# A change to a kernel

A Trainium2 kernel in raw Bass. Each change is traced through the code before it is run; then its result is given, and at the end why.

## The inputs

From the reference program:

~~~python
kernel_name = 'mk_flamingo_gated_d2_seqx_r8_b06e83'
~~~

The reference program's inputs, by name, type and shape:

~~~text
x: float32 [8, 256, 128]
ctx_1024: float32 [8, 512, 128]
g_xattn: float32 [2]
g_ffn: float32 [2]
L0_xattn_Wq: float32 [128, 128]
L0_xattn_bq: float32 [128]
L0_xattn_Wk: float32 [128, 128]
L0_xattn_bk: float32 [128]
L0_xattn_Wv: float32 [128, 128]
L0_xattn_bv: float32 [128]
L0_xattn_Wo: float32 [128, 128]
L0_xattn_bo: float32 [128]
L0_ffn_gate_w: float32 [8, 128]
L0_ffn_gate_b: float32 [8]
L0_ffn_w1: float32 [8, 512, 128]
L0_ffn_b1: float32 [8, 512]
L0_ffn_w2: float32 [8, 128, 512]
L0_ffn_b2: float32 [8, 128]
L1_xattn_sa_wq: float32 [128, 128]
L1_xattn_sa_bq: float32 [128]
L1_xattn_sa_wk: float32 [128, 128]
L1_xattn_sa_bk: float32 [128]
L1_xattn_sa_wv: float32 [128, 128]
L1_xattn_sa_bv: float32 [128]
L1_xattn_ln1_g: float32 [128]
L1_xattn_ln1_b: float32 [128]
L1_xattn_ca_wq: float32 [128, 128]
L1_xattn_ca_bq: float32 [128]
L1_xattn_ca_wk: float32 [128, 128]
L1_xattn_ca_bk: float32 [128]
L1_xattn_ca_wv: float32 [128, 128]
L1_xattn_ca_bv: float32 [128]
L1_xattn_ln2_g: float32 [128]
L1_xattn_ln2_b: float32 [128]
L1_xattn_fc1_w: float32 [128, 512]
L1_xattn_fc1_b: float32 [512]
L1_xattn_fc2_w: float32 [512, 128]
L1_xattn_fc2_b: float32 [128]
L1_xattn_ln3_g: float32 [128]
L1_xattn_ln3_b: float32 [128]
L1_ffn_g1: float32 [128]
L1_ffn_g2: float32 [128]
L1_ffn_wq: float32 [128, 128]
L1_ffn_wk: float32 [128, 32]
L1_ffn_wv: float32 [128, 32]
L1_ffn_wo: float32 [128, 128]
L1_ffn_gate: float32 [128, 4]
L1_ffn_w1: float32 [4, 128, 384]
L1_ffn_w2: float32 [4, 384, 128]
L1_ffn_w3: float32 [4, 128, 384]
~~~

## The kernel

This version passes the check below. Parts that the changes do not touch are left out, as marked.

~~~python
from contextlib import ExitStack
import numpy as np
import concourse.bass as bass
import concourse.mybir as mybir
from concourse.alu_op_type import AluOpType as ALU
F32 = mybir.dt.float32
BF16 = mybir.dt.bfloat16
ACT = mybir.ActivationFunctionType
AX = mybir.AxisListType
P = 128
D = 128
B = 8
SQ = 256
QT = SQ // P
SC = 512
HEADS = 16
HD = D // HEADS
PARTS = 3
ROWS = PARTS * PARTS * HD
MROW = ROWS
KROWS = MROW + PARTS
GH = 4
NG = HEADS // GH
VW = 32
SCALE = float(HD) ** -0.5
RING = 9
TWO_ONES = float(np.array(0x3F803F80, np.uint32).view(np.float32))
BIG = -1.0e30
E0, H0 = 8, 512
HALF = B // 2
GT = HALF * QT
TILE = 256
NT = HALF * SQ // TILE + E0 - 1
WRING = 4
WCOLS = 2 * H0 + H0 // P + D
E1, H1 = 4, 384
T1 = H1 // P
HF = 512
BLK = 512
NBLK = B * SQ // BLK
BT = BLK // P
EPS = 1e-5
EPS_RMS = 1.1920928955078125e-07
class Att:
    def __init__(self, name, keys, own_kv, rope, wo, tail):
        self.name, self.keys, self.own_kv, self.rope, self.wo, self.tail = name, keys, own_kv, rope, wo, tail
        self.kt = keys // P
        self.slots = HEADS * self.kt * SQ // 1024
        self.hps = HEADS // self.slots
        self.gs = self.slots // NG
        self.lead = 2 * self.gs + 1
        self.avs = self.kt // 2
    def units(self, s):
        return 1 if self.rope and s % self.gs else 2
ATTS = [
    Att("att0", SC, False, False, True, "gate"),
# ... lines 57 to 60 left out
N = len(ATTS) * B
RUNS = [(0, N)]
def att(n):
    return ATTS[n // B]
def run_of(n):
    return next((lo, hi) for lo, hi in RUNS if lo <= n < hi)
MISC_KINDS = ("xT", "q", "k", "v", "maxT", "ctx", "aT", "proj", "nT", "f.back", "f.nT", "m0.gate", "m0.rank",
              "m0.xT", "m0.down", "m1.gate", "m1.down")
E_KINDS = ("E", "m0.h", "f.h", "m1.h")
def post_items(n):
    a = att(n)
    if n < B and n % HALF == HALF - 1:
        return {4: [("ctx", n, 0)], 5: [("ctx", n, 1)], 6: [("aT", n, None)], 7: [("proj", n, None)],
                9: [("apply", n, None)], 10: [("nT", n, None)]}
    it = {6: [("ctx", n, 0)], 7: [("ctx", n, 1)], 15: [("nT", n, None)]}
    if a.wo:
        it[8] = [("aT", n, None)]
        it[10 if a.rope else 11] = [("proj", n, None)]
        it[12 if a.rope else 14] = [("apply", n, None)]
    else:
        it[8] = [("resid", n, None)]
        it[10] = [("center", n, None)]
        it[13] = [("apply", n, None)]
    return it
def s_units(n, s, u):
    out = [("S", n, (s, u))]
    a = att(n)
    gs = a.gs
    if u == a.units(s) - 1 and s % gs == gs - 1:
        out.append(("maxsplit", n, s // gs))
    return out
def s_plan(lo, hi):
    plan = {(n, s): [] for n in range(lo, hi) for s in range(att(n).slots)}
    plan[None] = []
    for n in range(lo, hi):
        a = att(n)
        for t in range(a.slots):
            at = t - a.lead
            if at >= 0:
                plan[(n, at)].append((n, t))
            elif n == lo:
                plan[None].append((n, t))
            else:
                p = att(n - 1)
# ... lines 105 to 108 left out
                else:
                    at = p.slots + at
                plan[(n - 1, at)].append((n, t))
    return plan
def ffn_items():
    it = {}
    def put(n, p, *steps):
        it.setdefault((n, p), []).extend(steps)
    for i in range(NBLK):
        n = 2 * B + 2 * i + 3
        put(n, 2, ("f.load", i, None))
        put(n, 5, ("f.h", i, 0))
        put(n, 6, ("f.h", i, 1))
        put(n, 12, ("f.down", i, None))
        put(n, 13, ("f.back", i, None))
        put(n, 14, ("f.stat", i, 0))
        put(n, 15, ("f.center", i, None))
        put(n + 1, 0, ("f.scale", i, None))
        put(n + 1, 2, ("f.gate", i, None))
        put(n + 1, 3, ("f.stat", i, 1))
        put(n + 1, 4, ("f.store", i, 0))
        put(n + 1, 5, ("f.again", i, None))
        put(n + 1, 6, ("f.stat", i, 2))
        put(n + 1, 7, ("f.store", i, 1))
        put(n + 1, 8, ("f.rms", i, None))
        put(n + 1, 11, ("f.nT", i, None))
        put(n + 1, 12, ("f.store", i, 2))
    for i in range(NBLK - 1):
        n = 3 * B + 2 * i + 3
        put(n, 3, ("m1.xload", i, None))
        if i < 2:
            put(n, 4, ("m1.load", i, None))
        put(n, 8, ("m1.gate", i, None))
        for k in range(5):
            put(n, 9 + k, ("m1.choose", i, k))
    return it
def moe0_items():
    it = {}
    def put(n, p, *steps):
        it.setdefault((n + p // 16, p % 16), []).extend(steps)
    put(0, 5, ("m0.const", 0, None))
    for k in range(2 * NT):
        put(1, 4 + 2 * k, ("m0.fill", k // NT, k % NT))
    for b in range(B):
        if b % HALF < HALF - 1:
            put(b + 2, 3, ("m0.gate", b, None))
            for k in range(3):
                put(b + 2, 5 + k, ("m0.choose", b, k))
            put(b + 2, 9, ("m0.rank", b, None))
    for g in range(B // HALF):
        last = HALF * g + HALF - 1
        n = last + 1
        put(n, 11, ("m0.gate", last, None))
        for k in range(3):
            put(n, 12, ("m0.choose", last, k))
        put(n, 13, ("m0.rank", last, None))
        for k in range(3):
            put(n, 14 + k, ("m0.plan", g, k))
        put(n, 16, ("m0.wload", g, 0))
        for j in range(GT):
            put(n, 16 + j // 2, ("m0.scatter", g, j))
        for k in range(1, WRING):
            put(n, 20, ("m0.wload", g, k))
        put(n, TILES_AT[g] - 2, ("m0.xload", g, 0), ("m0.xload", g, 1))
        for k in range(NT):
            p = TILES_AT[g] + k
            if k + WRING < NT:
                put(n, p + 3 + g, ("m0.wload", g, k + WRING))
            if k + 2 < NT:
                put(n, p + 1, ("m0.xload", g, k + 2))
        p = TILES_AT[g] + NT + 3
        m = B + HALF * g
        put(n, p, ("loadx", m, None))
        put(n, p + 1, ("loadx", m + 1, None))
        put(n, p + 2, ("xstat", m, None))
        put(n, p + 4, ("xapply", m, None))
        put(n, p + 5, ("xT", m, None), ("xstore", m, None))
        put(n, p + 6, ("q", m, None), ("qsplit", m, None), ("xstat", m + 1, None))
        put(n, p + 7, ("k", m, None), ("ksplit", m, 0))
        put(n, p + 8, ("qstore", m, None))
        put(n, p + 9, ("kstore", m, None))
    return it
def tile_items():
    it = {}
    for g in range(B // HALF):
        n = HALF * g + HALF
        for x in range(NT + 2):
            p = TILES_AT[g] + x
            it[(n + p // 16, p % 16)] = [(kind, g, x - lag) for lag, kind in ((1, "m0.h"), (2, "m0.down"), (0, "m0.xT"))
                                         if 0 <= x - lag < NT]
    return it
def expert_steps(k):
    def place(x):
        return x // (E1 * T1), (x // T1 % E1, x % T1)
    steps = []
    if 1 <= k <= NBLK * E1 * T1:
        steps.append(("m1.mul",) + place(k - 1))
    if k < NBLK * E1 * T1:
        steps.append(("m1.h",) + place(k))
    if k > T1 and k % T1 == 1:
        i, (e, _) = place(k - T1 - 1)
        steps.append(("m1.down", i, e))
        if e == E1 - 1:
            steps.append(("m1.store", i, None))
            if i + 2 < NBLK:
                steps.append(("m1.load", i + 2, None))
    return steps
def sends_near(n):
    return n < 2 * B and n % HALF == HALF - 1 and n > HALF
def sends_beside(n, arg):
    return n <= 2 * B - HALF + 1 and n % HALF == 1 and n > HALF and arg >= 2
def opens_half(n):
    return B <= n < 2 * B and n % HALF == 0
FFN_ITEMS = ffn_items()
TILES_AT = (24, 26)
MOE0_ITEMS = moe0_items()
TILE_ITEMS = tile_items()
QUARTERS = 4
QH = HEADS // QUARTERS
PARTS_AT = (0, 3, 7, 11)
WEIGHTS_AT = B + HALF - 1
def body(n, plan):
    a = att(n)
    lo, hi = run_of(n)
    items = {p: [] for p in range(16)}
    def put(p, *steps):
        items[p] += list(steps)
    put(1, ("maxT", n, 1))
    if n + 1 < hi:
        for hf in range(QUARTERS):
            put((3, 4, 7, 11)[hf] if opens_half(n + 1) else PARTS_AT[hf], ("loadqk", n + 1, hf))
    if n > lo:
        put(2, ("loadres", n - 1, None))
    put(4 if a.rope else 5, ("maxT", n, 2))
    put(8 if a.rope else 9, ("maxT", n, 3))
    if n + 1 < hi:
        put(13, ("maxT", n + 1, 0))
    if n + 2 < hi and not opens_half(n + 2):
        if n + 2 < 2 * B:
            put(0, ("xapply", n + 2, None))
            put(1, ("xT", n + 2, None))
            if n + 2 >= B:
                put(2, ("xstore", n + 2, None))
        long_k = att(n + 2).kt > 2
        put(2, ("q", n + 2, None), ("qsplit", n + 2, None))
        put(4, ("k", n + 2, None), ("ksplit", n + 2, 0))
        put(5, ("qstore", n + 2, None))
        if long_k:
            put(6, ("ksplit", n + 2, 1))
        put(10 if long_k else 9, ("kstore", n + 2, None))
    if n > lo:
        for p, st in post_items(n - 1).items():
            put(p, *st)
    if n + 1 < hi:
        put(12 if a.rope else 10, ("v", n + 1, None))
    if n + 3 < hi:
        if n + 3 < 2 * B and not (n + 3 >= B and (n + 3) % HALF < 2):
            put(8, ("loadx", n + 3, None))
            put(14, ("xstat", n + 3, None))
        if not B <= n + 3 < 2 * B:
            put(12, ("loadin", n + 3, None))
    for k in range(2):
        if 0 <= 2 * (n - WEIGHTS_AT) + k < 2 + 3 * E1:
            put((6, 12)[k], ("weights", n, 2 * (n - WEIGHTS_AT) + k))
    for p in range(16):
        put(p, *MOE0_ITEMS.get((n, p), ()))
        put(p, *FFN_ITEMS.get((n, p), ()))
    out = []
    per = 16 // a.slots
    for s in range(a.slots):
        ahead = [(m, t, u) for m, t in plan[(n, s)] for u in range(att(m).units(t))]
        units = [s_units(*x) for x in ahead]
        product = []
        if s >= a.gs:
            product = [("AV", n, (s // a.gs - 1, x)) for x in range(a.avs) if (x + 1) * a.gs // a.avs - 1 == s % a.gs]
        elif n > lo:
            p = att(n - 1)
# ... lines 286 to 303 left out
def weave(units, chunks):
    rest = chunks[1:]
    if not units:
        units = [[]]
    last, gaps = len(units) - 1, max(1, len(rest) - 1)
    out = list(chunks[0])
    for k, unit in enumerate(units):
        out += unit
        for i, chunk in enumerate(rest):
            if (2 * i * last + gaps) // (2 * gaps) == k:
                out += chunk
    return out
def project(n):
    steps = [("q", n, None), ("qsplit", n, None), ("k", n, None), ("ksplit", n, 0)]
    if att(n).kt > 2:
        steps.append(("ksplit", n, 1))
    return steps
def start_steps(plan):
    out = [("loadx", 0, None), ("loadin", 0, None), ("loadx", 1, None), ("loadin", 1, None)]
    out += [("k", 0, None), ("xstat", 0, None), ("ksplit", 0, 0), ("xapply", 0, None), ("xstat", 1, None)]
    out += [("xT", 0, None), ("q", 0, None), ("qsplit", 0, None), ("ksplit", 0, 1)]
    out += [("kstore", 0, None), ("qstore", 0, None)] + [("loadqk", 0, hf) for hf in range(QUARTERS)] + [("late", 0, None)]
    out += [("xapply", 1, None), ("xT", 1, None), ("v", 0, None)] + project(1) + [("tables", 0, None)]
    out += [("loadx", 2, None)]
    for k, (n, s) in enumerate(plan[None]):
        for u in range(2):
            out += s_units(n, s, u)
        if k == att(0).gs:
            out += [("maxT", 0, 0), ("qstore", 1, None), ("kstore", 1, None), ("loadin", 2, None)]
    return out + [("xstat", 2, None)]
def moe1_steps():
    n, last = N - 1, NBLK - 1
# ... lines 336 to 346 left out
def all_steps():
    out = []
    for lo, hi in RUNS:
        plan = s_plan(lo, hi)
        out += start_steps(plan)
        for n in range(lo, hi):
            out += body(n, plan)
    return out + moe1_steps()
STEPS = all_steps()
def count(kinds, last=lambda st: True):
    at = {}
    for st in STEPS:
        if st[0] in kinds and last(st):
            at[st] = len(at)
    return at
BANKS = 7
# ... lines 363 to 371 left out
        elif st[0] in MISC_KINDS:
# ... lines 373 to 381 left out
BANK = banks()
GROUP = count(("AV", "f.down"), lambda st: st[0] != "AV" or st[2][1] == att(st[1]).avs - 1)
def group(n, g):
    return GROUP[("AV", n, (g, att(n).avs - 1))]
def heads_half(n, h):
    return (("E", n, h // att(n).hps - 1), 1)
def ring_users():
    user = {}
    for st, c in RING_AT.items():
        if st[0] == "E":
            g = st[2] // att(st[1]).gs
            user[c] = ("av", group(st[1], g) + 1)
        elif st[0] == "f.h":
            user[c] = ("av", GROUP[("f.down", st[1], None)] + 1)
        else:
            user[c] = ("bank", ("m1.down", st[1], st[2][0]))
    return user
RING_AT = count(("E", "f.h", "m1.h"))
USER = ring_users()
IN_PER = {"att0": 16, "att1": 0, "att2": 32, "att3": 16}
OUT_PER = {"att0": 16, "att1": 32, "att2": 32, "att3": 32}
def in_count(n):
    return sum(IN_PER[att(m).name] for m in range(n % 2, n + 1, 2))
def out_count(n):
    return sum(OUT_PER[att(m).name] for m in range(n % 2, n + 1, 2))
def program(nc, dram, outs):
    es = ExitStack()
    with es:
        def sb(name, shape, dt=F32):
            return es.enter_context(nc.sbuf_tensor(name, shape, dt))
        def sem(name):
            return es.enter_context(nc.semaphore(name))
        def scratch(name, shape, dt=F32):
            return nc.dram_tensor(name, shape, dt, kind="Internal").ap()
        T = B * SQ
# ... lines 417 to 423 left out
        def k_parts(par, keys):
            flat = k_scr[par][0:PARTS * PARTS * P * keys]
            return flat.rearrange("(t p c) -> t p c", t=PARTS * PARTS, p=P)
        RES = {"att0": ("x", "x1"), "att1": ("z", "y1"), "att2": ("y1", "y2"), "att3": ("z4", "u")}
        NEXT = {"att1": "att2", "att2": "ffn", "att3": "moe1"}
        def batch_rows(name, b):
            return rows[name].rearrange("(b t p) d -> b p t d", p=P, t=QT)[b]
        def block_rows(name, i):
            return rows[name][i * BLK:(i + 1) * BLK, :].rearrange("(t p) d -> p t d", p=P)
        ps = es.enter_context(nc.psum_tensor("ps", [P, BANKS, 512], F32))
        av_ps = es.enter_context(nc.psum_tensor("av_ps", [P, 512], F32))
# ... lines 435 to 437 left out
        WI = {n: i for i, n in enumerate(("att0_q", "att0_k", "att0_v", "att0_o", "att1_q", "att1_k", "att1_v",
# ... lines 439 to 441 left out
        VI = {n: i for i, n in enumerate(("att0_bo", "att0_bv", "att1_bv", "att2_bv", "att1_g", "att1_b",
                                          "att2_g", "att2_b", "ffn_g", "ffn_b", "g1", "att3_g"))}
        cols = sb("cols", [P, 8])
        CI = {n: i for i, n in enumerate(("att0_q", "att0_k", "att1_q", "att1_k", "att2_q", "att2_k", "fc2_b"))}
# ... lines 446 to 448 left out
        GI = {"att0": 0, "ffn": 1, "moe0": 2, "moe1": 3}
# ... lines 450 to 470 left out
        def k_heads(keys):
            return Kst2[:, :, 0:HEADS * keys].rearrange("p a (h c) -> p a h c", h=HEADS)
# ... lines 473 to 475 left out
        OT = sb("OT", [P, 2, NG, SQ])
        xr = sb("xr", [P, 2, QT, D])
        xn = sb("xn", [P, QT, D])
        inT = sb("inT", [P, 2, SQ])
# ... lines 480 to 499 left out
        def norm_set(name, t):
            return {"stats": sb(f"{name}_stats", [P, t, 6]), "mv": sb(f"{name}_mv", [P, t, 2]),
                    "rin": sb(f"{name}_rin", [P, t]), "rstd": sb(f"{name}_rstd", [P, t])}
        LX, LA, LF = norm_set("lx", QT), norm_set("la", QT), norm_set("lf", BT)
        FB = sb("FB", [P, 6, BLK])
        def as_rows(buf):
            return buf.rearrange("p (t d) -> p t d", t=BT)
# ... lines 507 to 599 left out
        FIRST = 16 * 3
        VECS = 16
        LATE = 16 * 7
        W1 = 16 * (2 + 3 * E1)
        Y_EVEN, Y_ODD = (NT + 1) // 2, NT // 2
        def k_stores(n):
            return 16 * (PARTS * (n // 2 + 1) - (0 if n % 2 else PARTS - 1))
        def qk_loads(n):
            return 16 * (2 * (n // 2 + 1) + (0 if n % 2 else PARTS - 1))
        def bank(st):
            return ps[:, BANK[st][0], :]
        def filled(st):
            return bank_filled[BANK[st][0]]
        def drained(st):
            return bank_drained[BANK[st][0]]
        def uses(st):
            return BANK[st][1] + 1
        def wait_filled(eng, st):
            eng.wait_ge(filled(st), uses(st))
        def wait_drained(eng, st):
            eng.wait_ge(drained(st), uses(st))
        def m0_tile(g, k):
            return g * (Y_ODD if k % 2 else Y_EVEN) + k // 2
        def w_uses(g, k):
            return g * len(range(k % WRING, NT, WRING)) + k // WRING
        def f_stat(i, s):
            return 3 * i + s + 1
        block = es.enter_context(nc.Block())
        @block.sync
        def _(sp):
            def first(dst, src):
                sp.dma_start(dst, src).then_inc(first_loaded, 16)
            def late(dst, src):
                sp.dma_start(dst, src).then_inc(late_loaded, 16)
            def step(kind, n, arg):
                if kind in ("late", "loadx", "loadin", "qstore", "kstore", "loadqk", "maxT", "loadres", "nT", "weights", "xstore"):
                    att_step(kind, n, arg)
                elif kind == "m0.const":
                    sp.dma_start(m0c[:, :], dram["m0c"]).then_inc(m0c_loaded, 16)
                elif kind == "m0.fill":
                    sp.dma_start(xs_rows[n][arg * TILE:(arg + 1) * TILE, :], dram["blank"]).then_inc(blank_stored, 16)
                elif kind == "m0.xload":
                    if arg == 0:
                        sp.wait_ge(m0_sent, 16 * GT * (n + 1))
                    if m0_tile(n, arg):
                        prev = (n, arg - 2) if arg >= 2 else (n - 1, NT - 1 if (NT - 1) % 2 == arg else NT - 2)
                        wait_filled(sp, ("m0.xT",) + prev)
                    src = xs_rows[n][arg * TILE:(arg + 1) * TILE, :].rearrange("(t p) d -> p t d", p=P)
                    sp.dma_start(xs_in[:, arg % 2, :, :], src).then_inc(m0_xin[arg % 2], 16)
                elif kind == "m0.down":
                    wait_drained(sp, (kind, n, arg))
                    dst = ys_rows[n][arg * TILE:(arg + 1) * TILE, :].rearrange("(t p) d -> p t d", p=P)
                    sp.dma_start(dst, ys_out[:, arg % 2, :, :]).then_inc(m0_ystored[arg % 2], 16)
                elif kind == "f.load":
                    for m in (2 * B + 2 * n, 2 * B + 2 * n + 1):
                        sp.wait_ge(out_stored[m % 2], out_count(m))
                        sp.wait_ge(x_stored[m % 2], 16 * (B // 2))
                    if n:
                        sp.wait_ge(f_stored, 48 * n)
                    sp.dma_start(f_x, feat["ffn"][:, n * BLK:(n + 1) * BLK]).then_inc(f_loaded, 16)
                    sp.dma_start(f_res, block_rows("y2", n)).then_inc(f_loaded, 16)
                    sp.dma_start(f_res2, block_rows("x2", n)).then_inc(f_loaded, 16)
                elif kind == "f.store":
                    if arg == 0:
                        sp.wait_ge(f_stats, f_stat(n, 1))
                        sp.dma_start(block_rows("x3", n), f_res2).then_inc(f_stored, 16)
                    elif arg == 1:
                        sp.wait_ge(f_stats, f_stat(n, 2))
                        sp.dma_start(block_rows("z4", n), f_res).then_inc(f_stored, 16)
                    else:
                        wait_drained(sp, ("f.nT", n, None))
                        sp.dma_start(feat["att3"][:, n * BLK:(n + 1) * BLK], fT).then_inc(f_stored, 16)
                elif kind == "m1.xload":
                    for m in (3 * B + 2 * n, 3 * B + 2 * n + 1):
                        sp.wait_ge(out_stored[m % 2], out_count(m))
                    if n < 2:
                        sp.wait_ge(f_stored, 48 * NBLK)
                    else:
                        sp.wait_ge(q_split, N)
                        sp.wait_ge(k_split, N)
                    sp.dma_start(m1_x[n], feat["moe1"][:, n * BLK:(n + 1) * BLK]).then_inc(m1_xin[n], 16)
                elif kind == "m1.load":
                    par = n % 2
                    if n < 2:
                        sp.wait_ge(f_stored, 48 * NBLK)
                    else:
                        sp.wait_ge(m1_stored[par], 16 * (n // 2))
                    for m in (3 * B + 2 * n, 3 * B + 2 * n + 1):
                        sp.wait_ge(out_stored[m % 2], out_count(m))
                    sp.dma_start(m1_res[par], block_rows("u", n)).then_inc(m1_loaded[par], 16)
                    sp.dma_start(m1_res2[par], block_rows("x3", n)).then_inc(m1_loaded[par], 16)
                elif kind == "m1.store":
                    sp.wait_ge(m1_made, n + 1)
                    sp.dma_start(block_rows("out", n), m1_res2[n % 2]).then_inc(m1_stored[n % 2], 16)
            def att_step(kind, n, arg):
# ... lines 695 to 703 left out
                elif kind == "weights":
# ... lines 705 to 709 left out
                    else:
                        k = arg - 2
                        dst, src = ((w1_1, "w1_1"), (w3_1, "w3_1"), (w2_1, "w2_1"))[k // E1]
                        sp.dma_start(dst[:, k % E1], dram[src][:, k % E1]).then_inc(w1_loaded, 16)
                elif kind == "loadx":
                    if n >= 2:
                        sp.wait_ge(x_normed, n - 1)
# ... lines 717 to 725 left out
                elif kind == "loadin":
# ... lines 727 to 732 left out
                    if a.name != "att0":
                        src = feat[a.name].rearrange("p (b c) -> b p c", c=SQ)
                        sp.dma_start(inT[:, par, :], src[b]).then_inc(in_loaded[par], 16)
                    if not a.own_kv:
                        sp.dma_start(ctxT[:, par, :], dram["ctxT"][b]).then_inc(in_loaded[par], 16)
                elif kind == "qstore":
                    sp.wait_ge(q_split, n + 1)
                    if n >= 2:
# ... lines 741 to 743 left out
                    for t in range(PARTS):
                        src = qp[:, t, :].unsqueeze(1).to_broadcast([P, PARTS, SQ])
                        sp.dma_start(dst[:, t, :, :], src).then_inc(q_stored[par], 16)
                elif kind == "kstore":
                    sp.wait_ge(k_split, n + 1)
                    dst = k_parts(par, a.keys).rearrange("(r t) p c -> p r t c", r=PARTS)
# ... lines 750 to 775 left out
                elif kind == "nT":
# ... lines 777 to 781 left out
                    if a.name in NEXT:
                        dst = feat[NEXT[a.name]].rearrange("p (b c) -> b p c", c=SQ)
                        sp.dma_start(dst[b], nT[:, :]).then_inc(out_stored[par], 16)
            att_step("loadx", 0, None)
            first(ident[:, :], dram["ident"])
            first(wts[:, 0:4, :], dram["wts"][0:4].rearrange("w p d -> p w d"))
            first(cols[:, :], dram["cols"])
            att_step("loadin", 0, None)
            att_step("loadx", 1, None)
            att_step("loadin", 1, None)
            sp.dma_start(Kst[MROW:MROW + PARTS, :, :, :].bitcast(F32).rearrange("p a h c -> p (a h c)"), dram["ones"]) \
# ... lines 793 to 803 left out
        def _(po):
            made = [0]
            def counted(instruction):
                made[0] += 1
                instruction.then_inc(pool_made, 1)
            def settled():
                po.wait_ge(pool_made, made[0])
# ... lines 811 to 813 left out
            def split(src, parts, r, c0, c1, sem_in, need):
                po.wait_ge(sem_in, need)
                counted(po.tensor_copy(parts[:, 0, c0:c1], src[:, c0:c1]))
                settled()
                counted(po.tensor_tensor(r[:, c0:c1], src[:, c0:c1], parts[:, 0, c0:c1], ALU.subtract))
                settled()
                counted(po.tensor_copy(parts[:, 1, c0:c1], r[:, c0:c1]))
                settled()
                return po.tensor_tensor(parts[:, 2, c0:c1], r[:, c0:c1], parts[:, 1, c0:c1], ALU.subtract)
            def rsqrt(L, t, rms):
                mv, rin, rstd = L["mv"], L["rin"], L["rstd"]
                if rms:
                    counted(po.tensor_tensor(rin[:, 0:t], mv[:, 0:t, 0], mv[:, 0:t, 0], ALU.mult))
                    settled()
                    counted(po.tensor_tensor(rin[:, 0:t], rin[:, 0:t], mv[:, 0:t, 1], ALU.add))
                    settled()
                    counted(po.tensor_tensor(rin[:, 0:t], rin[:, 0:t], epss[:, 1, 0:t], ALU.add))
                else:
                    counted(po.tensor_tensor(rin[:, 0:t], mv[:, 0:t, 1], epss[:, 0, 0:t], ALU.add))
                settled()
                return po.tensor_tensor(rstd[:, 0:t], rin[:, 0:t], nhalf[:, 0:t], ALU.pow)
            def step(kind, n, arg):
                if kind == "qsplit" and n and not sends_near(n):
                    po.wait_ge(q_split, n)
                    po.wait_ge(q_stored[1 - n % 2], 48 * ((n + 1) // 2))
                    split(qf, qp, rq, 0, SQ, q_ready, n + 1).then_inc(q_split, 1)
                elif kind == "ksplit" and not sends_near(n):
                    po.wait_ge(k_split, n)
                    if n >= 1:
                        po.wait_ge(k_stored[1 - n % 2], k_stores(n - 1))
                    last = split(kf, kp, rk, SQ * arg, SQ * arg + SQ, k_ready, n + 1)
                    if arg == att(n).kt // 2 - 1:
                        last.then_inc(k_split, 1)
                    else:
                        counted(last)
                elif kind == "maxsplit" and not sends_beside(n, arg):
                    a, g = att(n), NG * n + arg
                    last_slot = (arg + 1) * a.gs - 1
                    po.wait_ge(max_split, g)
                    wait_drained(po, ("S", n, (last_slot, a.units(last_slot) - 1)))
                    if g >= 4:
# ... lines 855 to 864 left out
                    po.tensor_tensor(dst[:, :, 2, :], r3, dst[:, :, 1, :], ALU.subtract).then_inc(max_split, 1)
                elif kind == "xstat":
                    po.wait_ge(x_rstd, n)
                    po.wait_ge(x_stats, n + 1)
# ... lines 869 to 873 left out
                elif kind == "f.stat":
                    po.wait_ge(f_rstd, f_stat(n, arg) - 1)
                    po.wait_ge(f_stats, f_stat(n, arg))
                    rsqrt(LF, BT, arg == 2).then_inc(f_rstd, 1)
                elif kind == "m0.wload":
                    po.wait_ge(m0_planned, 2 * n + 1)
                    if arg >= WRING:
# ... lines 881 to 884 left out
                    po.indirect_dma_start(out=w_0[:, arg % WRING, :], out_offset=None, in_=dram["w_0"], in_offset=index) \
                        .then_inc(m0_win[arg % WRING], 16)
                elif kind == "m0.scatter":
                    po.wait_ge(m0_planned, 2 * n + 2)
                    po.wait_ge(blank_stored, 16 * 2 * NT)
                    index = bass.IndirectOffsetOnAxis(ap=ypos[:, n, arg:arg + 1], axis=0)
                    po.indirect_dma_start(out=xs_rows[n], out_offset=index, in_=zg[:, arg, :], in_offset=None) \
                        .then_inc(m0_sent, 16)
                elif kind == "loadx" and n >= B:
                    par, g = n % 2, (n - B) // HALF
                    po.wait_ge(m0_ystored[0], 16 * Y_EVEN * (g + 1))
# ... lines 896 to 908 left out
        def _(act):
# ... lines 910 to 913 left out
            def prob_free(st):
                if RING_AT[st] >= RING:
                    which, need = USER[RING_AT[st] - RING]
                    if which == "av":
                        act.wait_ge(av_filled, need)
                    else:
                        act.wait_ge(filled(need), uses(need))
            def step(kind, n, arg):
                st = (kind, n, arg)
                if kind == "E":
                    a = att(n)
                    prob_free(st)
                    w = SQ + P if a.rope else 2 * SQ
                    for half in range(2):
                        x = (st, half)
# ... lines 929 to 934 left out
                elif kind == "tables":
                    act.wait_ge(tables_loaded, 16 * 3)
                    act.activation(tg[:, :], gates[:, :], ACT.Tanh)
                    act.activation(maskb[:, :, :], mask_f, ACT.Copy).then_inc(tables_made, 1)
                elif kind == "xT":
                    act.wait_ge(filled(st), uses(st))
                    act.activation(inT[:, n % 2, :], bank(st)[:, 0:SQ], ACT.Copy).then_inc(drained(st), 1)
                elif kind == "q" and not att(n).rope:
                    act.wait_ge(filled(st), uses(st))
                    if n >= 1:
# ... lines 945 to 949 left out
                    act.sem_inc(drained(st), 1)
                elif kind == "k" and not att(n).rope:
                    keys = att(n).keys
                    act.wait_ge(filled(st), uses(st))
# ... lines 954 to 977 left out
                elif kind == "m0.gate" and n == 0:
                    act.wait_ge(m0c_loaded, 16)
                    act.activation(below[:, :], below_f, ACT.Copy).then_inc(below_made, 1)
                elif kind == "m0.xT":
                    act.wait_ge(filled(st), uses(st))
                    if arg >= 2:
# ... lines 984 to 1024 left out
        def _(ve):
# ... lines 1026 to 1029 left out
            def stats_of(L, src, t):
                ve.drain()
                for i in range(t):
                    ve.bn_stats(L["stats"][:, i, :], src[:, i, :])
                ve.drain()
                for i in range(t):
                    last = ve.bn_aggr(L["mv"][:, i, :], L["stats"][:, i, :])
                return last
            def apply_norm(L, dst, src, t):
                for i in range(t):
                    last = ve.tensor_scalar(dst[:, i, :], src[:, i, :], L["mv"][:, i, 0:1], L["rstd"][:, i:i + 1],
                                            ALU.subtract, ALU.mult)
                return last
            def center_gain(L, dst, src, gain, t):
                for i in range(t):
                    ve.scalar_tensor_tensor(out=dst[:, i, :], in0=src[:, i, :], scalar=L["mv"][:, i, 0:1],
                                            in1=vecs[:, VI[gain], :], op0=ALU.subtract, op1=ALU.mult)
            def scale_shift(L, dst, src, shift, t):
                for i in range(t):
                    last = ve.scalar_tensor_tensor(out=dst[:, i, :], in0=src[:, i, :], scalar=L["rstd"][:, i:i + 1],
                                                   in1=vecs[:, VI[shift], :], op0=ALU.mult, op1=ALU.add)
                return last
            def scale_rms(L, dst, src, gain, t):
                for i in range(t):
                    last = ve.scalar_tensor_tensor(out=dst[:, i, :], in0=src[:, i, :], scalar=L["rstd"][:, i:i + 1],
                                                   in1=vecs[:, VI[gain], :], op0=ALU.mult, op1=ALU.mult)
                return last
            def over(v, t):
                return vecs[:, VI[v], :].unsqueeze(1).to_broadcast([P, t, D])
            def split(src, parts, r, cs, sem_in, need):
                ve.wait_ge(sem_in, need)
                ve.tensor_copy(parts[:, 0, cs], src[:, cs])
                ve.drain()
                ve.tensor_tensor(r[:, cs], src[:, cs], parts[:, 0, cs], ALU.subtract)
                ve.drain()
                ve.tensor_copy(parts[:, 1, cs], r[:, cs])
                ve.drain()
                return ve.tensor_tensor(parts[:, 2, cs], r[:, cs], parts[:, 1, cs], ALU.subtract)
            def gate_of(name):
                return tg[:, GI[name]:GI[name] + 1]
# ... lines 1070 to 1086 left out
            def step(kind, n, arg):
                if kind[0:3] == "m0.":
                    moe0_step(kind, n, arg)
                elif kind[0:2] == "f.":
                    ffn_step(kind, n, arg)
                elif kind[0:3] == "m1.":
                    moe1_step(kind, n, arg)
                else:
                    att_step(kind, n, arg)
            def att_step(kind, n, arg):
                st, a, par = (kind, n, arg), att(n), n % 2
                if kind == "S":
# ... lines 1099 to 1103 left out
                    if a.kt == 4:
                        h = s
                        ve.tensor_reduce(nmax[:, g, u, h % GH:h % GH + 1], bank(st), AX.X, ALU.max,
                                         negate=True).then_inc(drained(st), 1)
                    elif a.rope:
                        k = s % a.gs * a.units(0) + u
                        dst = nmax[:, g, 1, 2 * k - 2:2 * k] if k else nmax[:, g, 0, :]
                        ve.tensor_reduce(dst, bank(st).rearrange("p (h k) -> p h k", h=2 if k else GH), AX.X,
                                         ALU.max, negate=True).then_inc(drained(st), 1)
                    else:
                        h = 2 * s + u
                        ve.tensor_reduce(nmax[:, g, :, h % GH:h % GH + 1],
                                         bank(st).rearrange("p (t k) -> p t k", t=QT), AX.X, ALU.max,
                                         negate=True).then_inc(drained(st), 1)
                elif kind == "xstat":
                    ve.wait_ge(x_loaded[par], 16 * (n // 2 + 1))
                    if n >= B:
                        ve.wait_ge(y_back[par], 16 * QT * ((n - B) // 2 + 1))
                        ve.scalar_tensor_tensor(out=xr[:, par, :, :], in0=yg[:, par, :, :], scalar=gate_of("moe0"),
                                                in1=xr[:, par, :, :], op0=ALU.mult, op1=ALU.add)
                    stats_of(LX, xr[:, par, :, :], QT).then_inc(x_stats, 1)
                elif kind == "xapply":
                    ve.drain()
                    ve.wait_ge(x_rstd, n + 1)
                    if n:
                        wait_filled(ve, ("xT", n - 1, None))
                    if n > B:
                        ve.wait_ge(z_stored, 16 * (n - B))
                    apply_norm(LX, xn, xr[:, par, :, :], QT).then_inc(x_normed, 1)
                elif kind == "tables":
                    ve.wait_ge(tables_made, 1)
                elif kind == "qsplit" and n == 0:
                    split(qf, qp, rq, slice(0, SQ), q_ready, 1).then_inc(q_split, 1)
                elif kind == "qstore" and sends_near(n):
                    ve.wait_ge(q_split, n)
                    ve.wait_ge(q_stored[1 - par], 48 * ((n + 1) // 2))
                    split(qf, qp, rq, slice(0, SQ), q_ready, n + 1).then_inc(q_split, 1)
                elif kind == "kstore" and sends_near(n):
                    ve.wait_ge(k_split, n)
                    ve.wait_ge(k_stored[1 - par], k_stores(n - 1))
                    split(kf, kp, rk, slice(0, a.keys), k_ready, n + 1).then_inc(k_split, 1)
                elif kind == "maxsplit" and sends_beside(n, arg):
                    g = NG * n + arg
                    ve.wait_ge(max_split, g)
                    ve.wait_ge(rows_landed[arg % 2], 16 * (g // 2) - 16)
                    src = nmax[:, arg, :, :]
                    r3 = mres[:, 0, :].rearrange("p (a b) -> p a b", a=QT)
                    dst = mparts[:, arg, :, :, :]
                    ve.drain()
                    ve.tensor_copy(dst[:, :, 0, :], src)
                    ve.drain()
                    ve.tensor_tensor(r3, src, dst[:, :, 0, :], ALU.subtract)
# ... lines 1156 to 1158 left out
                    ve.tensor_tensor(dst[:, :, 2, :], r3, dst[:, :, 1, :], ALU.subtract).then_inc(max_split, 1)
                elif kind in ("q", "k") and a.rope:
                    first = 0 if kind == "q" else 2
                    dst, ready, done = (qf, q_ready, q_split) if kind == "q" else (kf, k_ready, k_split)
# ... lines 1163 to 1170 left out
                elif kind == "v":
# ... lines 1172 to 1178 left out
                    for t in range(a.kt):
                        if a.rope:
                            last = ve.tensor_copy(dst[:, t], src[:, t])
                        else:
# ... lines 1183 to 1233 left out
            def moe0_step(kind, n, arg):
# ... lines 1235 to 1248 left out
                elif kind == "m0.rank":
# ... lines 1250 to 1265 left out
                    ve.tensor_reduce(rank[:, j:j + QT], got, AX.X, ALU.add)
                elif kind == "m0.plan":
                    ve.drain()
                    if arg == 0:
# ... lines 1270 to 1341 left out
                    def wide(v):
                        return v[:, :].unsqueeze(2).to_broadcast(bc)
# ... lines 1344 to 1396 left out
        def _(pe):
            pe.wait_ge(consts_made, 1)
            def step(kind, n, arg):
                st = (kind, n, arg)
                if st in BANK:
                    bank_free(st)
                if kind[0:3] == "m0.":
                    moe0_step(kind, n, arg)
                elif kind[0:2] == "f.":
                    ffn_step(kind, n, arg)
                elif kind[0:3] == "m1.":
                    moe1_step(kind, n, arg)
                else:
                    att_step(kind, n, arg)
            def bank_free(x):
                if BANK[x][1]:
                    pe.wait_ge(drained(x), BANK[x][1])
            def turn(dst, src, tiles):
                for t in range(tiles):
                    last = pe.transpose(dst[:, t * P:t * P + P], src(t), ident[:, :])
                return last
            def att_step(kind, n, arg):
                st, a, par = (kind, n, arg), att(n), n % 2
                Ks = k_heads(a.keys)
                if kind == "S":
# ... lines 1422 to 1424 left out
                    if a.kt == 4:
                        last = pe.matmul(bank(st), Qst[0:ROWS, par, s, u * P:u * P + P], Ks[0:ROWS, par, s, :],
                                         start=True, stop=True)
                    elif a.rope:
                        g, k = s // a.gs, s % a.gs * a.units(0) + u
                        heads, t, w = (range(2 * k - 2, 2 * k), 1, SQ) if k else (range(GH), 0, P)
# ... lines 1431 to 1442 left out
                elif kind == "E":
# ... lines 1444 to 1448 left out
                    for half in range(2):
                        x = (st, half)
                        bank_free(x)
                        for u in range(2):
                            h, t = arg * a.hps + (2 * half + u) // a.kt, (2 * half + u) % a.kt
                            o = bank(x)[:, u * SQ:(u + 1) * SQ]
                            if a.rope and t == 1:
                                o = bank(x)[:, u * SQ:u * SQ + P]
                                pe.matmul(o, Ks[0:KROWS, par, h, P:SQ], Qst[0:KROWS, par, h, P:SQ], start=True,
# ... lines 1458 to 1460 left out
                            last = pe.matmul(o, Ks[0:KROWS, par, h, t * P:t * P + P], Qst[0:KROWS, par, h, :],
                                             start=True, stop=not a.rope)
                            if a.rope:
                                last = pe.matmul(o[:, 0:P], identb[:, :], maskb[:, 1, :], start=False, stop=True)
                        last.then_inc(filled(x), 1)
                elif kind == "AV":
# ... lines 1467 to 1471 left out
                    for t in range(t0 * a.kt // a.avs, (t0 + 1) * a.kt // a.avs):
                        for hh in range(GH):
                            h = GH * g + hh
                            place, off = RING_AT[("E", n, h // a.hps)] % RING, (h % a.hps) * a.kt + t
                            w = P if a.rope and t == 1 else SQ
                            last = pe.matmul(av_ps[VW * hh:VW * hh + VW, SQ - w:SQ], Vx[:, par, t, h, :],
                                             prob[:, place, off * SQ:off * SQ + w], start=(t == 0),
                                             stop=(t == a.kt - 1))
                    if t0 == a.avs - 1:
                        last.then_inc(av_filled, 1)
                elif kind == "tables":
                    pe.wait_ge(tables_made, 1)
                elif kind == "xT":
                    pe.wait_ge(x_normed, n + 1)
                    turn(bank(st), lambda t: xn[:, t, :], QT).then_inc(filled(st), 1)
                elif kind in ("q", "k"):
                    if kind == "q" or n == 0:
                        pe.wait_ge(in_loaded[par], in_count(n))
                    if ("xT", n, None) in BANK and kind == "q":
                        wait_drained(pe, ("xT", n, None))
                    if kind == "q" or a.own_kv:
                        src, w = inT[:, par, :], SQ
                    else:
                        src, w = ctxT[:, par, 0:a.keys], a.keys
                    last = pe.matmul(bank(st)[:, 0:w], wts[:, WI[f"{a.name}_{kind}"], :], src, start=True, stop=True)
                    if a.rope:
                        last = pe.matmul(bank(st)[:, w:2 * w], wts[:, WI[f"{a.name}_{kind}s"], :], src, start=True,
                                         stop=True)
                    last.then_inc(filled(st), 1)
                elif kind == "v":
                    kv = inT if a.own_kv else ctxT
                    for t in range(a.kt):
                        last = pe.matmul(bank(st)[:, t * D:t * D + D], kv[:, par, t * P:t * P + P],
                                         wts[:, WI[a.name + "_v"], :], start=True, stop=True)
                    last.then_inc(filled(st), 1)
                elif kind == "maxT":
                    pe.wait_ge(max_split, NG * n + arg + 1)
# ... lines 1509 to 1529 left out
            def moe0_step(kind, n, arg):
# ... lines 1531 to 1539 left out
                elif kind == "m0.rank":
# ... lines 1541 to 1548 left out
                    pe.matmul(total, onesb[:, :], ohb[:, 1, :], start=False, stop=True).then_inc(filled(st), 1)
                elif kind == "m0.xT":
                    pe.wait_ge(m0_xin[arg % 2], 16 * (m0_tile(n, arg) + 1))
                    turn(bank(st), lambda t: xs_in[:, arg % 2, t, :], QT).then_inc(filled(st), 1)
                elif kind == "m0.h":
                    pe.wait_ge(m0_win[arg % WRING], 16 * (w_uses(n, arg) + 1))
                    wait_drained(pe, ("m0.xT", n, arg))
                    for half in range(2):
                        x = (st, half)
# ... lines 1558 to 1625 left out
def kernel(**inputs):
# ... lines 1627 to 1681 left out
    dram = {n: nc.dram_tensor(f"in_{n}", v.shape, mybir.dt.from_np(v.dtype), kind="ExternalInput").ap()
            for n, v in host.items()}
    out = nc.dram_tensor("out", (B * SQ, D), F32, kind="ExternalOutput").ap()
# ... lines 1685 to 1688 left out
~~~

## The check

Each version is built for the chip and then run in the instruction-level simulator with its race detector on. The run must end, and the outputs must be finite and agree with the reference within bounds. A version can fail by a data race, a semaphore race, a deadlock, NaN or inf, wrong values, a read of memory that it has not written, or a refusal by the build. The simulator fills memory that was never written with NaN and refuses most reads of bytes that still belong to an earlier tile. The race detector takes semaphore waits and drains, with what follows from them, as order. Queue order serves between TensorE's matmuls and transposes, except in the row-tile case below; on another engine it does not order a compute instruction's write after an earlier compute instruction's read, whatever the distance. It also counts as data races, when nothing orders them, two engines on one PSUM bank and 32-partition quadrant, reads included; two matmuls from different row tiles of one tiling mode into one bank and quadrant; and two Pool instructions in which different Q7 cores both read or both write the same 16 partitions, the cores being counted from each operand's start partition. A wait on an engine's compute instruction covers its earlier compute instructions. Most reads of SBUF or PSUM bytes last written under another tensor's name are refused, padding included.

## Change 1, to the kernel above

~~~diff
--- before.py
+++ after.py
@@ -163,12 +163,12 @@
             put(n, 12, ("m0.choose", last, k))
         put(n, 13, ("m0.rank", last, None))
         for k in range(3):
-            put(n, 14 + k, ("m0.plan", g, k))
-        put(n, 16, ("m0.wload", g, 0))
+            put(n, 13, ("m0.plan", g, k))
+        put(n, 14, ("m0.wload", g, 0))
         for j in range(GT):
-            put(n, 16 + j // 2, ("m0.scatter", g, j))
+            put(n, 14 + j // 2, ("m0.scatter", g, j))
         for k in range(1, WRING):
-            put(n, 20, ("m0.wload", g, k))
+            put(n, 18, ("m0.wload", g, k))
         put(n, TILES_AT[g] - 2, ("m0.xload", g, 0), ("m0.xload", g, 1))
         for k in range(NT):
             p = TILES_AT[g] + k
@@ -183,10 +183,9 @@
         put(n, p + 2, ("xstat", m, None))
         put(n, p + 4, ("xapply", m, None))
         put(n, p + 5, ("xT", m, None), ("xstore", m, None))
-        put(n, p + 6, ("q", m, None), ("qsplit", m, None), ("xstat", m + 1, None))
-        put(n, p + 7, ("k", m, None), ("ksplit", m, 0))
-        put(n, p + 8, ("qstore", m, None))
-        put(n, p + 9, ("kstore", m, None))
+        put(n, p + 6, ("k", m, None), ("ksplit", m, 0), ("q", m, None), ("qsplit", m, None))
+        put(n, p + 7, ("xstat", m + 1, None))
+        put(n, p + 8, ("qstore", m, None), ("kstore", m, None))
     return it
 def tile_items():
     it = {}
@@ -213,14 +212,16 @@
             if i + 2 < NBLK:
                 steps.append(("m1.load", i + 2, None))
     return steps
+def plans(n):
+    return 0 < n <= B and n % HALF == 0
 def sends_near(n):
     return n < 2 * B and n % HALF == HALF - 1 and n > HALF
 def sends_beside(n, arg):
-    return n <= 2 * B - HALF + 1 and n % HALF == 1 and n > HALF and arg >= 2
+    return HALF < n < 2 * B - HALF and (n % HALF == 1 and arg >= 1 or n % HALF == HALF - 1 and arg == 0)
 def opens_half(n):
     return B <= n < 2 * B and n % HALF == 0
 FFN_ITEMS = ffn_items()
-TILES_AT = (24, 26)
+TILES_AT = (26, 26)
 MOE0_ITEMS = moe0_items()
 TILE_ITEMS = tile_items()
 QUARTERS = 4
@@ -260,11 +261,11 @@
         for p, st in post_items(n - 1).items():
             put(p, *st)
     if n + 1 < hi:
-        put(12 if a.rope else 10, ("v", n + 1, None))
+        put(12 if a.rope or plans(n) else 10, ("v", n + 1, None))
     if n + 3 < hi:
         if n + 3 < 2 * B and not (n + 3 >= B and (n + 3) % HALF < 2):
-            put(8, ("loadx", n + 3, None))
-            put(14, ("xstat", n + 3, None))
+            put(5 if plans(n) else 8, ("loadx", n + 3, None))
+            put(11 if plans(n) else 14, ("xstat", n + 3, None))
         if not B <= n + 3 < 2 * B:
             put(12, ("loadin", n + 3, None))
     for k in range(2):
@@ -833,7 +834,7 @@
                 settled()
                 return po.tensor_tensor(rstd[:, 0:t], rin[:, 0:t], nhalf[:, 0:t], ALU.pow)
             def step(kind, n, arg):
-                if kind == "qsplit" and n and not sends_near(n):
+                if kind == "qsplit" and n and not (sends_near(n) or opens_half(n)):
                     po.wait_ge(q_split, n)
                     po.wait_ge(q_stored[1 - n % 2], 48 * ((n + 1) // 2))
                     split(qf, qp, rq, 0, SQ, q_ready, n + 1).then_inc(q_split, 1)
@@ -1134,7 +1135,7 @@
                     ve.wait_ge(tables_made, 1)
                 elif kind == "qsplit" and n == 0:
                     split(qf, qp, rq, slice(0, SQ), q_ready, 1).then_inc(q_split, 1)
-                elif kind == "qstore" and sends_near(n):
+                elif kind == "qstore" and (sends_near(n) or opens_half(n)):
                     ve.wait_ge(q_split, n)
                     ve.wait_ge(q_stored[1 - par], 48 * ((n + 1) // 2))
                     split(qf, qp, rq, slice(0, SQ), q_ready, n + 1).then_inc(q_split, 1)
~~~

### Trace

1. The diff, in order.
- `moe0_items`: the three `m0.plan` steps go to place 13, `m0.wload` 0 and the scatters to 14 on, the other ring loads to 18.
- Same function: `("k", m)`, `("ksplit", m, 0)` now precede `("q", m)`, `("qsplit", m)` at p+6. `xstat` m+1 goes to p+7, and both stores to p+8.
- New `plans(n)` is true for n = 4 and 8. `sends_beside` gets a new set (n = 5, 9 with arg >= 1; n = 7, 11 with arg 0).
- `TILES_AT` becomes (26, 26).
- `body`: `v`, `loadx` and `xstat` move in bodies 4 and 8.
- Pool `qsplit` excludes n = 8 and 12; Vector does that split at `qstore`. It touches qf, qp, rq, `q_split`, `q_stored`.

2. Plan moves. In body 4 the order is `nT` 3 at place 10, `m0.gate` 3 at 11, choose at 12, rank then three plans at 13. `put(n, 13, ("m0.rank"...))` is written before the plan loop, so Vector still sees rank first. `m0.plan` opens with `ve.drain()`. Pool's `wload` waits `m0_planned, 2 * n + 1` and the scatter waits `2 * n + 2`, so consumers are held wherever they are placed. The inside of the plan is left out.

3. Scatter and blanks. GT = 4*2 = 8, so scatters sit at 14..17. `blank_stored, 16 * 2 * NT` with NT = 4+8-1 = 11 needs 22 fills. They are issued from (1, 4) at every second place to 1 + 46//16 = body 3. Sync issues them without a wait, so the Pool wait is met.

4. Tiles. With g = 0 the tiles run from 26 to 26+12 = 38. `m0.xload` 0 and 1 are at 24, after the scatters at 17, and are guarded by `m0_sent`. Refill `wload` k+4 is at p+3, while `m0.down` k is at p+2. The loads of batch 8 start at p = 26+11+3 = 40, that is body 6 place 8. They wait on `m0_ystored`. This order holds.

5. Moved `loadx` and `xstat`. In body 4, `loadx` 7 needs `x_normed` >= 6. `xapply` 5, the sixth, is in body 3 place 0. `xstat` 7 at place 11 follows `xapply` 6 at place 0, so LX is free. For body 8, `loadx` 11 needs `x_normed` >= 10, met by `xapply` 9 in body 7. `xstat` 9 at 47 (body 6 place 15) follows `xapply` 8 at 44. No stale LX arises. The middle of `loadx` is left out.

6. `sends_beside`. For n = 5, arg 1: g = 21, and Vector waits `max_split` >= 21 and `rows_landed[1]` >= 16*10-16 = 144, nine landings of odd g, the last being g = 17, which used the same `mparts[:, 1]`. For n = 7, arg 0: g = 28, wait 208 = 13 landings, the last g = 24. `mres[:, 0, :]` passes between Pool and Vector under `max_split`. The counts fit. Can the two engines block each other? Pool at g waits `max_split` >= g, which the earlier Vector step supplies in step order, so no cycle appears.

7. The q split on Vector, n = 8. `ve.wait_ge(q_split, 8)` covers the split of 7, itself on Vector because `sends_near(7)` holds. `q_stored[1]` >= 48*4 = 192 equals four stores (1, 3, 5, 7), so qp is free. `q_ready` >= 9 covers qf. Pool's next split, n = 9, waits `q_split` >= 9, raised by Vector at body 7 place 0. Sync's `qstore` 8 waits the same count. For n = 12 the numbers are 12 and 48*6 = 288, also right. rq is protected by the same count. This part closes.

8. The swap of k and q. For batch 8, `xT` is at 45 (body 6 place 13) and `k` at 46 (place 14). Which operand does k read? On PE: `if kind == "q" or a.own_kv: src, w = inT[:, par, :], SQ`. The att1 constructor is left out, but `IN_PER` gives att1 0, `loadin` is skipped for `B <= n + 3 < 2 * B`, and `ctxT` would be loaded only by `loadin`. So att1 takes its keys from inT, and k of batch 8 reads `inT[:, 0, :]`.

9. Who writes it? ScalarE, in `xT`: `act.activation(inT[:, n % 2, :], bank(st)[:, 0:SQ], ACT.Copy).then_inc(drained(st), 1)`. The PE wait for that is `if ("xT", n, None) in BANK and kind == "q": wait_drained(pe, ("xT", n, None))`. It is for q alone. Before the change, q 8 ran ahead of k 8 on the TensorE queue, so q's wait covered k. Now k 8 comes first and takes neither that wait nor the `in_loaded` one. The start list also puts k first, but only for batch 0, which reads ctxT.

10. Could another wait close it? `bank_free` makes k wait for the previous user of k's own bank. At places 13 and 14 of body 6 the printed items put no MISC step between `xT` 8 and `k` 8: `apply` 5 is not one, and batch 9 is excluded from `xstat`. If the MISC kinds rotate over two or more banks, k's earlier user is not `xT`; with one bank it would be. The body of `banks` is left out. The explicit `xT` wait in q would be redundant with one bank, so it points weakly to several.

11. Other ordering: an E or AV of slot 14 might wait on a ScalarE instruction after the copy. AV at slot 14 reads group 2, whose E slots 8..11 precede slot 13, so it gives nothing. E's bank wait depends on the unseen bank split and the unseen order within the slot. The engines are separate processors joined only by semaphores, as the Trainium skill's architecture page states, so TensorE program order does not make it see ScalarE's write.

12. `v` moved to place 12 in bodies 4 and 8: `v` 5 is still before AV of batch 5 and `v` 9 before AV of 9. `v` 9 follows q 9, whose wait covers inT.

13. Weighing. The moved plans, scatters, max splits and q split keep their waits. The k projection of batches 8 and 12 loses its only printed wait on the transpose copied into inT. An unseen bank assignment could still order it. The likeliest first failure is a data race on `inT` between ScalarE's copy and TensorE's read in batch 8; a pass would need the bank wait to cover it.

Verdict before the run: it fails with a data race (chance of passing: 37 in 100).

### Result

The version failed with a data race.

~~~text
RaceCondition: Single-core race (core 0)
WRITE(inT) without proper synchronization with prior op READ(inT) which is PE instruction #2245, but this WRITE is only synchronized with PE instructions through #2238.
Prior Instruction I-15332 :  PE Matmult wait:S[bank_drained5]>=117 out=[dt.float32@ps_set+2560:[[3584, 128], [1, 256]]] in=[dt.float32@inT_set:[[512, 128], [1, 256]], dt.float32@wts_set+640:[[2048, 128], [1, 128]]] start_tensor_calc=True stop_tensor_calc=True tile_size=(128, 128) tile_position=(0, 0)  update:S[bank_filled5]++1
Current Instruction I-5718 : ACT Activation wait:S[bank_filled6]>=167 out=[dt.float32@inT_set:[[512, 128], [1, 256]]] in=[dt.float32@ps_set+3072:[[3584, 128], [1, 256]], 0, 1, 0] func=ActivationFunctionType.Copy  update:S[bank_drained6]++1
~~~

## Trying a fix

Steps 8 and 9 found it. PE #2245 reads `inT` parity 0 with `wts` column 640, index 5, `att1_k`. Its only printed wait, `bank_drained5` >= 117, misses the ScalarE copy of `xT`, which knows TensorE through #2238 only. The k projection needs that `wait_drained`.

~~~diff
--- before.py
+++ after.py
@@ -1489,5 +1489,5 @@
                     if kind == "q" or n == 0:
                         pe.wait_ge(in_loaded[par], in_count(n))
-                    if ("xT", n, None) in BANK and kind == "q":
+                    if ("xT", n, None) in BANK and (kind == "q" or a.own_kv):
                         wait_drained(pe, ("xT", n, None))
                     if kind == "q" or a.own_kv:
~~~

Every projection that reads `inT` after a transpose now waits for the copy, in batches 8 and 12 too. Batch 0 places k before `xT` but reads `ctxT`, so `own_kv` keeps it out and avoids a deadlock. The copy's own producer precedes k on TensorE, so no cycle arises. No count changes. The remaining risk is a second fault, hidden so far, in the moved max splits, plans or left-out ScalarE waits. Chance of passing: 83 in 100.

The patched version passed the check.

The run confirms the added k wait. The patched version was not run on a chip. It cures the fault and keeps the whole change. Behind a q of the same batch, k's wait repeats what q already waited for. The forecast's "Every projection" is too wide: `v` takes no such wait and rests on q and k ahead of it on the TensorE queue.

## Why change 1 failed

Before the swap, q came first on the TensorE queue and its wait for the `xT` copy covered the k behind it. With k first, nothing orders the reported k after the copy.

The deciding rule is in the code and the checker's text: only a semaphore orders ScalarE's write against TensorE's read. The Trainium skill's architecture page says engines run in parallel and synchronize only through semaphores, so a chip could project stale data (not run).

The trace in hindsight. The verdict before the run was right. Step 9 decided it: the `wait_drained` is "for q alone", so k lost its cover. One detail is false: step 11 speaks of an AV at slot 14, but for att0 (`gs` 4, `avs` 2) the printed `product` line puts AV only at slots with `s % a.gs` equal to 1 or 3. Group 2 is thus read at slots 13 and 15, and slot 14 has none. Its finding that AV gives no order at slot 14 stands. Steps 8 and 10 rested on left-out lines, the att1 constructor and `banks`. The result settles the first: k reads inT with the `att1_k` weights. In the reported pair, which is batch 12's, k and `xT` use banks 5 and 6, so `bank_free` does not order them. Step 11's doubt, whether some E wait orders them, is settled for the reported pair, since the checker found no order. The trace named no second fault, and the patched version passed with one line changed.

To carry over. When two steps on one in-order queue are swapped, check which of them carries the wait on their shared operand: the one that used to follow may have relied on the other's wait.
